# A change to a kernel

A Trainium2 kernel in raw Bass. Each change is traced through the code before it is run; then its result is given, and at the end why.

## The inputs

From the reference program:

~~~python
kernel_name = 'mk_cond_seq_d2_seqx_r8_97dd11'
~~~

The reference program's inputs, by name, type and shape:

~~~text
x: float32 [16, 128, 144]
cond_1152: float32 [16, 144]
L0_cond_W_qkv: float32 [144, 432]
L0_cond_b_qkv: float32 [432]
L0_cond_W_proj: float32 [144, 144]
L0_cond_b_proj: float32 [144]
L0_cond_W_fc1: float32 [144, 576]
L0_cond_b_fc1: float32 [576]
L0_cond_W_fc2: float32 [576, 144]
L0_cond_b_fc2: float32 [144]
L0_cond_W_ada: float32 [144, 864]
L0_cond_b_ada: float32 [864]
L1_cond_P: float32 [144, 64]
L1_cond_W: float32 [2016, 144]
L1_cond_b: float32 [2016]
~~~

## The kernel

This version passes the check below. Parts that the changes do not touch are left out, as marked.

~~~python
from contextlib import ExitStack
from math import factorial
import concourse.bass as bass
from concourse import mybir
ALU = mybir.AluOpType
ACT = mybir.ActivationFunctionType
AX = mybir.AxisListType
F32 = mybir.dt.float32
BF16 = mybir.dt.bfloat16
I32 = mybir.dt.int32
class Links:
    def __init__(self, eng, sem, apart=None):
        self.eng, self.sem, self.base, self.n, self.apart = eng, sem, 0, 0, apart
    def link(self, ins):
        self.n += 1
        ins.then_inc(self.sem, 1)
        wait(self.eng, self.sem, self.base + self.n, self.apart)
    def mark(self, ins):
        self.n += 1
        ins.then_inc(self.sem, 1)
        return self.n
    def need(self, mark):
        wait(self.eng, self.sem, self.base + mark, self.apart)
    def paired(self, body, per, first, loop_first, loop_last, last):
        for b in range(first, loop_first):
            body(b, b % 2)
        if loop_last < loop_first:
# ... lines 28 to 35 left out
        self.n += per * (loop_last - loop_first + 1)
        for b in range(loop_last + 1, last + 1):
            body(b, b % 2)
def wait(eng, sem, value, apart=None):
    if isinstance(value, int) and value <= 0:
        return
    eng.wait_ge(sem, value)
    if apart is not None and not isinstance(value, int):
        eng.sem_inc(apart, 1)
def adaln_block_then_rotation(nc, x, cond, W_qkv, b_qkv, W_proj, b_proj, W_fc1, b_fc1, W_fc2, b_fc2,
                              W_ada, b_ada, P, W, bvec, gates_dram, out):
    B, L, C = x.shape
    H = 16
    D = C // H
    FF = W_fc1.shape[1]
    RD = P.shape[1]
    NSK = W.shape[0]
    EPS = 1e-6
    SCALE = float(D) ** -0.5
    C1, C2 = 128, C - 128
    K2 = C2 + 1
    SL = 32
    NC = B // 2
    FK = FF // 128
    FR = FF - 128 * FK
    NQ = B // 4
    WP = 126
    WK = NSK // WP
    N_ID, N_FILL, N_STACK = 7, 11, 4
    VS, VO = 48, 16
    SQ = 4
    DEG = 12
    THETA = 1.58
    XSQ = 12
    assert B >= 12 and DEG == 12 and L == 128 and NSK == RD * (RD - 1) // 2 and WP * WK == NSK and B % 2 == 0
    with ExitStack() as ctx:
        def sb(name, shape, dt=F32):
            return ctx.enter_context(nc.sbuf_tensor(name, shape, dt))
        def sem(name):
            return ctx.enter_context(nc.semaphore(name))
        banks = ctx.enter_context(nc.psum_tensor("banks", [128, 8, 512], F32))
# ... lines 77 to 113 left out
        QT, QM = sb("QT", [128, 4, 128]), sb("QM", [128, 4, 128])
        KT = [sb(f"KT{p}", [128, 4, 128]) for p in range(3)]
        V = [sb(f"V{p}", [128, H, VS]) for p in range(3)]
        E = sb("E", [128, 2, 4, 2, 128])
        Osb = sb("Osb", [128, 256])
        rsum = sb("rsum", [128, H])
        ON = sb("ON", [128, C])
# ... lines 121 to 135 left out
        ET = sb("ET", [RD, 2, RD])
        PT = sb("PT", [RD, C])
        Z = sb("Z", [128, 3 * RD])
# ... lines 139 to 159 left out
        s_ldc, s_lda, s_ldb, s_ldq, s_ldp, s_ldm, s_ldP = (
            sem(n) for n in ("s_ldc", "s_lda", "s_ldb", "s_ldq", "s_ldp", "s_ldm", "s_ldP"))
        s_ldx = [sem(f"s_ldx{n}") for n in range(4)]
        s_ldw = [sem(f"s_ldw{n}") for n in range(4)]
        s_win, s_sP, k_pool, k_stack = sem("s_win"), sem("s_sP"), sem("k_pool"), sem("k_stack")
# ... lines 165 to 173 left out
        s_Bs, s_Np, s_N, s_ev, s_od, s_high, s_Y, s_X, s_Xp, s_xsp, s_xs, s_xd, s_R, s_Bm, s_fro = (
            sem(n) for n in ("s_Bs", "s_Np", "s_N", "s_ev", "s_od", "s_high", "s_Y", "s_X", "s_Xp", "s_xsp", "s_xs", "s_xd", "s_R", "s_Bm", "s_fro"))
        s_Gp, s_Z, s_var1, s_rstd1, s_var2, s_rstd2 = (
            sem(n) for n in ("s_Gp", "s_Z", "s_var1", "s_rstd1", "s_var2", "s_rstd2"))
        (s_xn, s_xnT, s_hT, s_qkv, s_stk, s_V, s_kT, s_KT, s_qT, s_QT, s_S, s_max, s_qmT, s_qz, s_QM, s_ST, s_E, s_pv, s_O, s_Ot,
         s_on, s_OnT, s_oT, s_proj, s_pr, s_x1, s_st1) = (
# ... lines 180 to 189 left out
        def main_bank(b):
            return bank[2] if b < 4 else bank[7]
        def rest_bank(b):
            return bank[3] if b < 4 else bank[6]
        s_rep, s_repP, s_mod2r = (sem(n) for n in ("s_rep", "s_repP", "s_mod2r"))
        def within(b, first, last):
            return not isinstance(b, int) or first <= b <= last
        def normalizing(b):
            return within(b, -2, B - 3)
        def prepares(b):
            return within(b, -1, B - 2)
        def scoring(b):
            return within(b, 0, B - 1)
        def weighing(b):
            return within(b, 1, B)
        def closing(b):
            return within(b, 2, B + 1)
        FIRST = 3
        STEPS = {}
# ... lines 209 to 213 left out
        def columns_left(k):
            return slice(k + 1, RD + k + 1), slice(2 * RD + k, 3 * RD)
        def only(b, step):
            return isinstance(b, int) and b == step
        ENTRIES, MATRIX, POWER, HALVES, ODD, SQUARE = 2, 5, 7, 10, 11, 12
        def power(b):
            return isinstance(b, int) and POWER <= b < POWER + 3
        def squaring(b):
            return isinstance(b, int) and SQUARE <= b < SQUARE + SQ
        def scored(n):
            return banks[:, 0:4, 0:256]
        block = ctx.enter_context(nc.Block())
        @block.sync
        def _(sp):
# ... lines 228 to 230 left out
            def load_x(n):
                sp.dma_start(x_all[:, 4 * n:4 * n + 4, :], xv[:, 4 * n:4 * n + 4, :]).then_inc(s_ldx[n], 16)
            load_x(0)
            for p in range(2):
# ... lines 235 to 270 left out
            def store(n):
                sp.wait_ge(m_out, n + 1)
                sp.dma_start(out[2 * n:2 * n + 2, :, :].rearrange("b t c -> t b c"),
                             x_all[:, 2 * n:2 * n + 2, :]).then_inc(s_out, 16)
            for n in range(B // 2):
                store(n)
            sp.wait_ge(s_out, 16 * (B // 2))
        @block.gpsimd
        def _(pool):
            lk = Links(pool, o_pool, s_apart[0])
            link = lk.link
            made = {}
            def make(ins, done):
                made[done] = made.get(done, 0) + 1
                ins.then_inc(done, 1)
                pool.wait_ge(done, made[done])
            def diagonal(t, own=slice(0, 128)):
                size = t.shape[1]
                make(nc.gpsimd.affine_select(out=t, in_=zeros[own, 0:size], compare_op=ALU.not_equal, fill=1.0,
                                             base=0, pattern=[[-1, size]], channel_multiplier=1), k_id)
            def below_diagonal(t, own, fill):
                make(nc.gpsimd.affine_select(out=t, in_=zeros[own, 0:RD], compare_op=ALU.is_ge, fill=fill,
                                             base=0, pattern=[[1, RD]], channel_multiplier=-1), k_id)
            lo, hi = slice(0, 64), slice(64, 128)
            make(nc.gpsimd.memset(zeros[:, :], 0.0), k_zero)
            make(nc.gpsimd.memset(wqkv2[:, :], 0.0), k_pad)
            make(nc.gpsimd.memset(wfc1b[:, :], 0.0), k_pad)
            diagonal(ident[:, :])
            for own in (lo, hi):
                diagonal(eye2[own, :], own)
            for own in (lo, hi):
                below_diagonal(negmask[own, :], own, -1.0)
            for own in (lo, hi):
                make(nc.gpsimd.affine_select(out=upper[own, :], in_=zeros[own, 0:RD], compare_op=ALU.is_ge, fill=1.0,
                                             base=0, pattern=[[-1, RD]], channel_multiplier=1), k_id)
            assert made[k_id] == N_ID
            for t, value in ((hT2, 1.0), (qstk[0], 0.0), (qstk[1], 0.0), (kstk, 0.0), (V[0], 0.0), (V[1], 0.0), (V[2], 0.0),
                             (wskT2, 0.0)):
                nc.gpsimd.memset(t[...], value).then_inc(k_pool, 1)
            pool.wait_ge(k_pool, 7)
            nc.gpsimd.memset(kstk[:, :, D:D + 1], 1.0).then_inc(k_stack, 1)
            for p in range(3):
                nc.gpsimd.memset(V[p][:, :, VO + D:VO + D + 1], 1.0).then_inc(k_stack, 1)
            def inverse_roots(first, last, seen, n, done):
                wait(pool, seen, n, s_apart[0])
                var = mv[:, first:last, 1:2].rearrange("p b a -> p (b a)")
                link(nc.gpsimd.tensor_scalar(rstd[:, first:last], var, EPS, None, ALU.add))
                nc.gpsimd.tensor_tensor(rstd[:, first:last], rstd[:, first:last], mhalf[:, first:last],
                                        ALU.pow).then_inc(done, 1)
            pool.wait_ge(k_fill, 3)
            inverse_roots(0, 4, s_var1, 1, s_rstd1)
            def square_root(k):
                wait(pool, s_Gstep, k + 1)
                at = slice(k, k + 1)
                link(nc.gpsimd.tensor_tensor(root[:, at], rec[:, at], mhalf[:, 0:1], ALU.pow))
                nc.gpsimd.tensor_tensor(nroot2[:, at], root[:, at], mtwo[:, :], ALU.mult).then_inc(s_root, 1)
            def masked_column(k):
                wait(pool, s_Bstep, k)
                nc.gpsimd.tensor_tensor(zm[:, :], Z[:, k + 2 * RD:k + 2 * RD + 1], negmask[:, k:k + 1],
                                        ALU.mult).then_inc(s_zm, 1)
            def column_cleared(b):
                pool.wait_ge(s_qmT, b + 1)
                nc.gpsimd.memset(qstk[b % 2][:, :, D:D + 1], 0.0).then_inc(s_qz, 1)
            def added(b):
                pool.wait_ge(s_pr, b + 1)
                nc.gpsimd.tensor_tensor(x_all[:, b, :], x_all[:, b, :], tmp[:, :], ALU.add).then_inc(s_x1, 1)
            def scales_of_U():
                pool.wait_ge(s_Bstep, RD - 1)
                nc.gpsimd.tensor_tensor(dG[:, :], Z[:, 0:RD], eye2[:, :], ALU.mult).then_inc(s_diag, 1)
                nc.gpsimd.tensor_tensor(dB[:, :], Z[:, 2 * RD:3 * RD], eye2[:, :], ALU.mult).then_inc(s_diag, 1)
                pool.wait_ge(s_dred, 2)
                link(nc.gpsimd.tensor_tensor(usc[:, 2:3], usc[:, 0:1], mhalf[:, 0:1], ALU.pow))
                link(nc.gpsimd.tensor_scalar(usc[:, 3:4], usc[:, 1:2], 0.0, -2.0, ALU.is_ge, ALU.mult))
                nc.gpsimd.tensor_scalar(usc[:, 0:1], usc[:, 3:4], 1.0, usc[:, 2:3], ALU.add, ALU.mult).then_inc(s_usc, 1)
            def attention(b):
                for q in range(4):
                    if q == 0 and within(b, 3, B + 1):
                        added(b - 3)
                    if STEPS.get((b, q), RD) < RD - 1:
                        square_root(STEPS[b, q])
                        masked_column(STEPS[b, q])
                    if q == 3 and 0 <= b < 3:
                        inverse_roots(4 * b + 4, 4 * b + 8, s_var1, b + 2, s_rstd1)
                    if q == 1 and b in (8, 12, 16):
                        inverse_roots(b - 8, b - 4, s_var2, b // 4 - 1, s_rstd2)
                    if q == 0 and within(b, 1, B - 2):
                        column_cleared(b - 1)
                    if q == 3 and b == B + 1:
                        added(B - 1)
                    if q == 1 and b == B:
                        scales_of_U()
            for k in range(FIRST):
                square_root(k)
                masked_column(k)
            for b in range(0, B + 2):
                attention(b)
            inverse_roots(B - 4, B, s_var2, 4, s_rstd2)
            pool.wait_ge(s_gld, 16)
            pool.wait_ge(s_ldm, 16 * (7 + 2 * FK))
            pool.wait_ge(s_R, 1)
            gb = Dm[:, :, :].rearrange("p c n -> p (c n)")[:, 0:C]
            for b in range(B):
                wait(pool, m_x1b, b)
                nc.gpsimd.tensor_tensor(gb, bfc2[:, :], gates[:, b, C:2 * C], ALU.mult).then_inc(m_gb, 1)
                pool.wait_ge(m_gb, b + 1)
                pool.wait_ge(m_xn, 2 * b + 2)
                nc.gpsimd.tensor_tensor(x_all[:, b, :], x_all[:, b, :], gb, ALU.add).then_inc(m_x1b, 1)
        @block.scalar
        def _(act):
            lk = Links(act, o_act)
            link = lk.link
            act.dma_start(wada1[:, :], W_ada[0:C1, :]).then_inc(s_lda, 16)
            act.dma_start(wada2[0:C2, :], W_ada[C1:C, :]).then_inc(s_lda, 16)
            act.dma_start(wada2[C2:K2, :], b_ada.rearrange("(a n) -> a n", a=1)).then_inc(s_lda, 16)
            act.wait_ge(s_ldc, 16)
            nc.scalar.activation(sexp[:, :], cond_sb[:, :], ACT.Exp, scale=-1.0).then_inc(s_sil, 1)
            act.dma_start(wqkv1[:, :], W_qkv[0:C1, :]).then_inc(s_ldq, 16)
            act.wait_ge(k_pad, 1)
            act.dma_start(wqkv2[0:C2, :], W_qkv[C1:C, :]).then_inc(s_ldq, 16)
            act.dma_start(wqkv2[C2:K2, :], b_qkv.rearrange("(a n) -> a n", a=1)).then_inc(s_ldq, 16)
            def generator_weights(n):
                act.wait_ge(s_wTp, n + 1)
                nc.scalar.activation(wskT1[:, 504 * n:504 * n + 504], bank[2 * (n % 2)][:, 0:504], ACT.Copy).then_inc(s_wTd1, 1)
            def evacuated(M, bk, seen, n, done):
                act.wait_ge(seen, n)
                nc.scalar.activation(M[:, :, :].rearrange("p c n -> p (c n)"), bank[bk][:, :], ACT.Copy).then_inc(done, 1)
            def generator_entries(n):
                act.wait_ge(s_vP, n + 1)
                nc.scalar.activation(v[:, 1 + 504 * n:505 + 504 * n], bank[5 - n % 2][0:B, 0:504], ACT.Copy).then_inc(s_v, 1)
            def modulated(b):
                act.wait_ge(s_xnT, b + 1)
                wait(act, s_qkv, b)
                for t, m, n in ((hT1[:, :], mod1, C1), (hT2[0:C2, :], mod2, C2)):
                    nc.scalar.activation(t, bank[4][0:n, (0 if n == C1 else 128):(128 if n == C1 else 256)], ACT.Identity,
                                         bias=m[:, 0, b:b + 1], scale=m[:, 1, b:b + 1]).then_inc(s_hT, 1)
            def modulated_main(b):
                act.wait_ge(m_xnT, b + 1)
                wait(act, m_fc1, b // 4 - 1)
                nc.scalar.activation(hT1q[b // 4 % 2][:, 128 * (b % 4):128 * (b % 4) + 128], main_bank(b)[:, 0:128], ACT.Identity,
                                     bias=mod1[:, 2, b:b + 1], scale=mod1[:, 3, b:b + 1]).then_inc(m_hT, 1)
            def keys_copied(b):
                act.wait_ge(s_kT, b + 1)
                wait(act, s_ST, 2 * b - 4)
                nc.scalar.activation(KT[b % 3][:, :, :].rearrange("p j t -> p (j t)"), bank[5], ACT.Copy).then_inc(s_KT, 1)
            def queries_copied(b):
                act.wait_ge(s_qT, b + 1)
                wait(act, s_S, 2 * b)
                nc.scalar.activation(QT[:, :, :].rearrange("p j t -> p (j t)"), bank[4], ACT.Copy).then_inc(s_QT, 1)
            def queries_again(b):
                act.wait_ge(s_qmT, b + 1)
                wait(act, s_ST, 2 * b)
                nc.scalar.activation(QM[:, :, :].rearrange("p j t -> p (j t)"), bank[5], ACT.Copy).then_inc(s_QM, 1)
            def stacked(b):
                act.wait_ge(s_qkv, b + 1)
                wait(act, s_qmT, b - 1)
                wait(act, s_kT, b)
                def per_head(which):
                    return bank[4][:, C * which:C * which + C].rearrange("p (h d) -> p h d", h=H)
                nc.scalar.activation(qstk[b % 2][:, :, 0:D], per_head(0), ACT.Copy, scale=SCALE).then_inc(s_stk, 1)
                nc.scalar.activation(kstk[:, :, 0:D], per_head(1), ACT.Copy).then_inc(s_stk, 1)
                wait(act, s_pv, 2 * b - 4)
                nc.scalar.activation(V[b % 3][:, :, VO:VO + D], per_head(2), ACT.Copy).then_inc(s_V, 1)
            def exponentials(b, g):
                act.wait_ge(s_ST, 2 * b + g + 1)
                wait(act, s_pv, 2 * b - 1 + g)
                nc.scalar.activation(E[:, g, :, :, :].rearrange("p r j t -> p r (j t)"), scored(g), ACT.Exp).then_inc(s_E, 1)
            def attention(b):
# ... lines 438 to 458 left out
                if power(b):
                    evacuated((N1, N2, N3)[b - POWER], 5, s_Np, b - POWER + 1, s_N)
                if squaring(b):
                    evacuated(Xm, 5, s_Xp, b - SQUARE + 1, s_X)
# ... lines 463 to 474 left out
            modulated(0)
            act.wait_ge(k_stack, N_STACK)
            stacked(0)
            keys_copied(0)
            queries_copied(0)
            for n in range(4):
                generator_weights(n)
            for b in range(0, B + 2):
                attention(b)
            def gelu(Q, k):
                if k == FK:
                    act.wait_ge(m_f4, Q + 1)
                    wait(act, m_fc2, 4 * (Q - 1))
                    nc.scalar.activation(gTl[Q % 2][:, :], bank[4][:, 0:256], ACT.Gelu_apprx_tanh).then_inc(m_gT, 1)
                else:
                    act.wait_ge(m_fc1, Q + 1)
                    nc.scalar.activation(gT[Q % 2][:, k, :], bank[k][:, :], ACT.Gelu_apprx_tanh).then_inc(m_gT, 1)
            def x2T_evacuated(Q):
                act.wait_ge(m_x2T, Q + 1)
                wait(act, m_z, Q)
                nc.scalar.activation(xT1q[:, :], bank[0][:, :], ACT.Copy).then_inc(m_xT, 1)
            def z_evacuated(Q):
                act.wait_ge(m_z, Q + 1)
                wait(act, m_rot, Q)
                nc.scalar.activation(zq[:, :], bank[2][:, 0:256], ACT.Copy).then_inc(m_zT, 1)
            for Q in range(NQ):
                for j in range(4):
                    if Q + 1 < NQ:
                        modulated_main(4 * Q + 4 + j)
                    if j == 0:
                        gelu(Q, FK)
                for k in range(FK):
                    gelu(Q, k)
            for Q in range(NQ):
                x2T_evacuated(Q)
                z_evacuated(Q)
        @block.vector
        def _(dve):
            lk = Links(dve, o_dve)
            link = lk.link
            TT, TS, STT = nc.vector.tensor_tensor, nc.vector.tensor_scalar, nc.vector.scalar_tensor_tensor
            def flat(t):
                return t[:, :, :].rearrange("p c n -> p (c n)")
            def fill(t, value):
                nc.vector.memset(t, value).then_inc(k_fill, 1)
            fill(sT2[:, :], 1.0)
            fill(mhalf[:, :], -0.5)
            fill(mtwo[:, :], -2.0)
            fill(v[:, 0:1], 0.0)
            fill(wfc2b[:, :, :], 0.0)
            fill(wproj2[:, :], 0.0)
            fill(ones[:, :], 1.0)
            fill(A0[:, :, :], 0.0)
            for p in range(2):
                fill(halves[64 * p:64 * p + 64, 0:128], 0.0)
            fill(oT2[:, :], 1.0)
            for i in range(XSQ):
                lk.mark(nc.vector.memset(limit[:, i:i + 1], 2 * (THETA * 2 ** (SQ + i)) ** 2))
                lk.mark(nc.vector.memset(halving[:, i:i + 1], 0.5 ** (i + 1)))
            dve.wait_ge(k_fill, N_FILL)
            for p in range(2):
                ins = nc.vector.memset(halves[64 * p:64 * p + 64, 64 * p:64 * p + 64], 1.0)
                lk.mark(ins) if p == 0 else link(ins)
            dve.wait_ge(s_sil, 1)
            link(TS(sexp[:, :], sexp[:, :], 1.0, None, ALU.add))
            link(nc.vector.reciprocal(sexp[:, :], sexp[:, :]))
            TT(sil[:, :], cond_sb[:, :], sexp[:, :], ALU.mult).then_inc(s_sil, 1)
            dve.wait_ge(s_sTp, 1)
            nc.vector.tensor_copy(sT1[:, :], bank[6][0:C1, 0:B]).then_inc(s_sT, 1)
            nc.vector.tensor_copy(sT2[0:C2, :], bank[6][0:C2, B:2 * B]).then_inc(s_sT, 1)
            def gram_copied():
                dve.wait_ge(k_id, N_ID)
                dve.wait_ge(s_Gp, 1)
                nc.vector.tensor_copy(Z[:, 0:RD], bank[7][:, 0:RD]).then_inc(s_Z, 1)
                nc.vector.tensor_copy(Z[:, 2 * RD:3 * RD], bank[7][:, RD:2 * RD]).then_inc(s_Z, 1)
                nc.vector.tensor_copy(Z[:, RD:2 * RD], eye2[:, :]).then_inc(s_Z, 1)
                nc.vector.tensor_copy(PT[:, :], bank[7][0:RD, 2 * RD:2 * RD + C]).then_inc(s_Z, 1)
            def moments(n):
                dve.wait_ge(s_ldx[n], 16)
                for b in range(4 * n, 4 * n + 4):
                    ins = nc.vector.bn_stats(stats[:, b, :], x_all[:, b, :])
                link(ins)
                for b in range(4 * n, 4 * n + 4):
                    ins = nc.vector.bn_aggr(mv[:, b, :], stats[:, b, :])
                ins.then_inc(s_var1, 1)
            def modulations(half, src):
                dve.wait_ge(s_adaP, half + 1)
                for m, n, o in ((mod1, C1, 0), (mod2, C2, 2 * B)):
                    nc.vector.tensor_copy(m[:, 2 * half, :], src[0:n, o:o + B]).then_inc(s_mod, 1)
                    TS(m[:, 2 * half + 1, :], src[0:n, o + B:o + 2 * B], 1.0, None, ALU.add).then_inc(s_mod, 1)
            def gates_copied():
                dve.wait_ge(s_adaP, 3)
                nc.vector.tensor_copy(gates_sb[:, :], bank[3][0:B, 128:128 + 2 * C]).then_inc(s_gsb, 1)
            def conditions_by_parity():
                dve.wait_ge(s_sT, 2)
                for to, t in ((sP1, sT1), (sP2, sT2)):
                    nc.vector.tensor_copy(to[:, :, :], t[:, :].rearrange("k (c p) -> k p c", p=2)).then_inc(s_sP, 1)
            def generator_weights(n):
                dve.wait_ge(s_wTp, n + 1)
                dve.wait_ge(k_pool, 8)
                nc.vector.tensor_copy(wskT2[0:C2, 504 * n:504 * n + 504],
                                      bank[1 + 2 * (n % 2)][0:C2, 0:504]).then_inc(s_wTd2, 1)
            def identities():
                link(nc.vector.tensor_copy(eye8[:, :, :], eye2[:, :].rearrange("p (a n) -> p a n", a=1).to_broadcast([128, 8, RD])))
            def triangles():
                dve.wait_ge(s_win, 16 * (RD - 1))
                TT(A0[:, :, :], A0[:, :, :], upper[:, :].rearrange("p (a n) -> p a n", a=1).to_broadcast([128, NC, RD]),
                   ALU.mult).then_inc(s_L, 1)
            def generator(part):
                if part == 0:
                    dve.wait_ge(s_LTp, 1)
                    TT(flat(Bm), bank[5], flat(A0), ALU.subtract).then_inc(s_Bm, 1)
                if part == 1:
                    dve.wait_ge(s_Bm, 1)
                    link(TT(flat(A0), flat(Bm), flat(Bm), ALU.mult))
                if part == 2:
                    nc.vector.tensor_reduce(rowsq[:, :], A0[:, :, :], AX.X, ALU.add).then_inc(s_rsq, 1)
            eye_c = eye2[:, :].rearrange("p (a n) -> p a n", a=1).to_broadcast([128, NC, RD])
            def scaled(part):
                def each(t):
                    return t[:, :].rearrange("p (a i) -> p a i", a=1).to_broadcast([128, NC, XSQ])
                if part == 0:
                    dve.wait_ge(s_frp, 1)
                    nc.vector.tensor_copy(fro[:, :], bank[5][:, 0:NC]).then_inc(s_fro, 1)
                    dve.wait_ge(s_fro, 1)
                    link(TT(over[:, :, :], fro[:, :].rearrange("p (c a) -> p c a", a=1).to_broadcast([128, NC, XSQ]),
                            each(limit), ALU.is_gt))
                if part == 1:
                    link(TT(over[:, :, :], over[:, :, :], each(halving), ALU.mult))
                    link(nc.vector.tensor_reduce(nsc[:, :], over[:, :, :], AX.X, ALU.add))
                if part == 2:
                    link(TS(nsc[:, :], nsc[:, :], -(0.5 ** SQ), 0.5 ** SQ, ALU.mult, ALU.add))
                    TT(Bm[:, :, :], Bm[:, :, :], nsc[:, :].rearrange("p (c a) -> p c a", a=1).to_broadcast([128, NC, RD]),
                       ALU.mult).then_inc(s_Bs, 1)
            def even(j):
                return (-1) ** j / factorial(2 * j)
            def odd(j):
                return (-1) ** j / factorial(2 * j + 1)
            def first_power(part):
                dve.wait_ge(s_N, 1)
                if part == 0:
                    STT(flat(evenL), flat(N1), even(1), flat(eye8), ALU.mult, ALU.add).then_inc(s_ev, 1)
                if part == 1:
                    STT(flat(oddL), flat(N1), odd(1), flat(eye8), ALU.mult, ALU.add).then_inc(s_od, 1)
                if part == 2:
                    STT(flat(evenH), flat(N1), even(4) / even(3), flat(eye8), ALU.mult, ALU.add).then_inc(s_ev, 1)
                if part == 3:
                    STT(flat(oddH), flat(N1), odd(4) / odd(3), flat(eye8), ALU.mult, ALU.add).then_inc(s_od, 1)
            def second_power(part):
                dve.wait_ge(s_N, 2)
                dve.wait_ge(s_ev, 2)
                dve.wait_ge(s_od, 2)
                if part == 0:
                    STT(flat(evenL), flat(N2), even(2), flat(evenL), ALU.mult, ALU.add).then_inc(s_ev, 1)
                if part == 1:
                    STT(flat(oddL), flat(N2), odd(2), flat(oddL), ALU.mult, ALU.add).then_inc(s_od, 1)
                if part == 2:
                    STT(flat(evenH), flat(N2), even(5) / even(3), flat(evenH), ALU.mult, ALU.add).then_inc(s_ev, 1)
                if part == 3:
                    STT(flat(oddH), flat(N2), odd(5) / odd(3), flat(oddH), ALU.mult, ALU.add).then_inc(s_od, 1)
            def third_power():
                dve.wait_ge(s_N, 3)
                dve.wait_ge(s_ev, 4)
                STT(flat(evenH), flat(N3), even(6) / even(3), flat(evenH), ALU.mult, ALU.add).then_inc(s_ev, 1)
            def halves_joined(part):
                dve.wait_ge(s_high, 1)
                dve.wait_ge(s_od, 4)
                if part == 0:
                    STT(flat(evenL), bank[5], even(3), flat(evenL), ALU.mult, ALU.add).then_inc(s_ev, 1)
                if part == 1:
                    STT(flat(oddL), bank[4], odd(3), flat(oddL), ALU.mult, ALU.add).then_inc(s_od, 1)
            def exponential(part):
                dve.wait_ge(s_high, 2)
                dve.wait_ge(s_ev, 6)
                if part == 0:
                    TT(flat(Ym), flat(evenL), bank[5], ALU.add).then_inc(s_Y, 1)
                if part == 1:
                    TT(flat(Xm), flat(evenL), bank[5], ALU.subtract).then_inc(s_X, 1)
            def replicas(part):
                if part == 0:
                    lk.mark(nc.vector.memset(xrq[:, :, :, :], 0.0))
                    link(nc.vector.memset(rep[:, :, :], 0.0))
                    return
                nc.vector.tensor_copy(rep[:, :, 0:C2], ident[0:C2, 0:C2].rearrange("p (a n) -> p a n", a=1)
                                      .to_broadcast([C2, FK, C2])).then_inc(s_rep, 1)
                nc.vector.tensor_reduce(onerow[:, :], ident[:, C2:128:32], AX.X, ALU.add).then_inc(s_rep, 1)
                for j in range(4):
                    ins = nc.vector.tensor_reduce(group[:, j:j + 1], ident[:, 32 * j + 32 - C2:32 * j + 32], AX.X, ALU.add)
                link(ins)
            def any_over(part):
                dve.wait_ge(s_rep, 2)
                dve.wait_ge(s_repP, 1)
                dve.wait_ge(s_anyp, 1)
                if part == 0:
                    TS(mod2r[:, 0, :], bank[4][:, 32:32 + B], onerow[:, :], None, ALU.add).then_inc(s_mod2r, 1)
                    nc.vector.tensor_copy(mod2r[:, 1, :], bank[4][:, 32 + B:32 + 2 * B]).then_inc(s_mod2r, 1)
                    return
                link(nc.vector.tensor_reduce(nsc[0:32, 0:1], bank[4][0:32, NC:2 * NC], AX.X, ALU.add))
                nc.vector.tensor_copy(flag[0:1, 0:1], nsc[0:1, 0:1]).then_inc(s_flag, 1)
# ... lines 674 to 696 left out
            def normalized(b):
                wait(dve, s_xnT, b)
                dve.wait_ge(s_rstd1, b // 4 + 1)
                TS(xn[:, :], x_all[:, b, :], mv[:, b, 0:1], rstd[:, b:b + 1], ALU.subtract, ALU.mult).then_inc(s_xn, 1)
            def normalized_again(b):
                wait(dve, m_xnT, b - 3)
                dve.wait_ge(s_rstd2, b // 4 + 1)
                TS(xnq[:, b % 4, :], x_all[:, b, 0:C1], mv[:, b, 0:1], rstd[:, b:b + 1],
                   ALU.subtract, ALU.mult).then_inc(m_xn, 1)
                TS(xrq[:, b % 4, :, 0:C2], x_all[:, b:b + 1, C1:C].to_broadcast([128, FK, C2]), mv[:, b, 0:1], rstd[:, b:b + 1],
                   ALU.subtract, ALU.mult).then_inc(m_xn, 1)
            def modulated_rest(b):
                dve.wait_ge(m_xnT, b + 1)
                wait(dve, m_fc1, b // 4 - 1)
                TS(hT2q[b // 4 % 2][:, 128 * (b % 4):128 * (b % 4) + 128], rest_bank(b)[:, 0:128], mod2r[:, 1, b:b + 1],
                   mod2r[:, 0, b:b + 1], ALU.mult, ALU.add).then_inc(m_h2, 1)
            def eliminations(k):
                G, B = k < RD - 1, k > 0
# ... lines 715 to 732 left out
                    got_pivot = lk.mark(STT(w[:, :], cB[:, :], root[:, j], bkk, ALU.add, ALU.subtract))
                if G:
                    lk.need(got_cG)
                    cols = columns_left(k)[0]
                    STT(Z[:, cols], bank[7][:, cols], cG[:, kk], Z[:, cols], ALU.mult, ALU.add).then_inc(s_Gstep, 1)
                if B:
                    lk.need(got_pivot)
                    link(nc.vector.reciprocal(w[:, :], w[:, :]))
                    link(STT(cB[:, :], c[:, :], w[:, :], cG[:, j], ALU.mult, ALU.add))
                    cols = columns_left(k)[1]
                    STT(Z[:, cols], bank[7][:, cols], cB[:, :], Z[:, cols], ALU.mult, ALU.add).then_inc(s_Bstep, 1)
            def gated(b):
                dve.wait_ge(s_proj, b + 1)
                wait(dve, s_x1, b)
                TT(tmp[:, :], bank[6][:, 256:256 + C], gates[:, b, 0:C], ALU.mult).then_inc(s_pr, 1)
            def statistics(b):
                dve.wait_ge(s_x1, b + 1)
                nc.vector.bn_stats(stats[:, b, :], x_all[:, b, :]).then_inc(s_st1, 1)
            def divided(b):
                dve.wait_ge(s_Ot, b + 1)
                wait(dve, s_OnT, b)
                slots = bank[7][:, 256:512].rearrange("p (h s) -> p h s", h=H)
                link(nc.vector.reciprocal(rsum[:, :].rearrange("p (h a) -> p h a", a=1), slots[:, :, D:D + 1]))
                TT(ON[:, :].rearrange("p (h d) -> p h d", h=H), slots[:, :, 0:D],
                   rsum[:, :].rearrange("p (h a) -> p h a", a=1).to_broadcast([128, H, D]), ALU.mult).then_inc(s_on, 1)
            def variances(first, last):
                dve.wait_ge(s_st1, last)
                for b in range(first, last):
                    ins = nc.vector.bn_aggr(mv[:, b, :], stats[:, b, :])
                ins.then_inc(s_var2, 1)
            def transposed_E():
                dve.wait_ge(s_ETp, 1)
                for p in range(2):
                    nc.vector.tensor_copy(ET[:, p, :], bank[4][0:RD, 512 - RD:512]).then_inc(s_ET, 1)
                dve.wait_ge(s_diag, 2)
                nc.vector.tensor_reduce(usc[:, 0:1], dG[:, :], AX.X, ALU.add).then_inc(s_dred, 1)
                nc.vector.tensor_reduce(usc[:, 1:2], dB[:, :], AX.X, ALU.add).then_inc(s_dred, 1)
            def scaled_UT():
                dve.wait_ge(s_UTp, 1)
                dve.wait_ge(s_usc, 1)
                TS(UT[:, :], bank[4][:, 0:C], usc[:, 0:1], None, ALU.mult).then_inc(s_UT, 1)
                TS(UTr[:, :, :], bank[4][0:RD, C - 32:C].rearrange("p (a n) -> p a n", a=1).to_broadcast([RD, 4, 32]),
                   usc[0:RD, 0:1], None, ALU.mult).then_inc(s_UT, 1)
            def U_copied():
                dve.wait_ge(s_Up, 1)
                nc.vector.tensor_copy(U1[:, :], bank[4][:, 0:RD]).then_inc(s_U, 1)
                for j in range(4):
                    TS(U2m[:, j, :], bank[4][:, RD:2 * RD], group[:, j:j + 1], None, ALU.mult).then_inc(s_U, 1)
            def maximum(b, g):
                dve.wait_ge(s_S, 2 * b + g + 1)
                wait(dve, s_qmT, b - 1)
                nc.vector.tensor_reduce(qstk[b % 2][:, 8 * g:8 * g + 8, D:D + 1].rearrange("p (j r) a -> p r (j a)", r=4),
                                        scored(g).rearrange("p r (j m) -> p r j m", j=2),
                                        AX.X, ALU.max, negate=True).then_inc(s_max, 1)
            def attention(b):
                for q in range(4):
                    if scoring(b) and q % 2 == 0:
                        maximum(b, q // 2)
                    if q == 2 and b == MATRIX:
                        generator(0)
                    if q == 2 and b == MATRIX + 1:
                        scaled(0)
                    if q == 2 and b == HALVES:
                        halves_joined(0)
                    if q == 2 and b == ODD:
                        exponential(0)
                        exponential(1)
                    if (b, q) in STEPS:
                        eliminations(STEPS[b, q])
                    if q == 1 and within(b, 3, B + 1):
                        statistics(b - 3)
                    if q == 1 and b == B + 1:
                        modulated_rest(0)
                    if q == 1 and closing(b):
                        divided(b - 2)
                    if q == 1 and b == B + 1:
                        modulated_rest(1)
                    if q == 2 and normalizing(b):
                        normalized(b + 2)
                    if q == 3 and b == B + 1:
                        modulated_rest(2)
                    if q == 3 and closing(b):
                        gated(b - 2)
                    if q == 3 and b == B + 1:
                        statistics(B - 1)
                    if q == 0 and b == B:
                        transposed_E()
                    if q == 1 and b == B:
                        scaled_UT()
                    if q == 3 and b == B:
                        U_copied()
                        dve.wait_ge(s_mod2r, 2)
                        for j in range(4):
                            normalized_again(j)
                    if q == 2 and b == B + 1:
                        more_squarings_then_R()
                    if q == 3 and b in (7, 11, 15):
                        variances(b - 7, b - 3)
                    if q == 3 and b == B + 1:
                        variances(B - 4, B)
                        modulated_rest(3)
                    if b == POWER + 1:
                        first_power(q)
                    if b == POWER + 2:
                        second_power(q)
                    if q == 0 and b == HALVES:
                        third_power()
                    if q == 3 and b == HALVES:
                        halves_joined(1)
                    if q == 1 and 0 <= b < 3:
                        moments(b + 1)
                    if q == 3 and b == 1:
                        identities()
                    if q == 2 and b == 2:
                        replicas(0)
                    if q == 3 and b == 2:
                        replicas(1)
                    if q == 3 and b == MATRIX - 1:
                        triangles()
                    if q == 3 and b == MATRIX:
                        generator(1)
                    if q == 0 and b == MATRIX + 1:
                        generator(2)
                    if q == 3 and b == MATRIX + 1:
                        scaled(1)
                    if q == 0 and b == POWER:
                        scaled(2)
                    if q >= 2 and b == POWER:
                        any_over(q - 2)
                    if q == 3 and b == 1:
                        dve.wait_ge(s_gld, 16)
            moments(0)
            modulations(0, bank[6])
            gram_copied()
            normalized(0)
            modulations(1, bank[3])
            eliminations(0)
            gates_copied()
            normalized(1)
            conditions_by_parity()
            generator_weights(0)
            eliminations(1)
            generator_weights(1)
            generator_weights(2)
            eliminations(2)
            generator_weights(3)
            for b in range(0, B + 2):
                attention(b)
            def products_evacuated():
                dve.wait_ge(s_Mp, 1)
                for n in range(4):
                    nc.vector.tensor_copy(M_all[:, 2 * n:2 * n + 2, :].rearrange("p s c -> p (s c)"),
                                          bank[n][:, 0:2 * C]).then_inc(s_M, 1)
            def x2_made(b):
                dve.wait_ge(m_fc2, b + 1)
                TT(tmp[:, :], bank[5 + b % 2][:, 0:C], gates[:, b, C:2 * C], ALU.mult).then_inc(m_tmp, 1)
                dve.wait_ge(m_tmp, b + 1)
                dve.wait_ge(m_x1b, b + 1)
                TT(x_all[:, b, :], tmp[:, :], x_all[:, b, :], ALU.add).then_inc(m_x2, 1)
                dve.wait_ge(m_x2, b + 1)
                nc.vector.tensor_copy(x2r[:, b // 4, b % 4, :], x_all[:, b, C - 32:C]).then_inc(m_x2r, 1)
            def x2T_rest_evacuated(Q):
                dve.wait_ge(m_x2T, Q + 1)
                wait(dve, m_z, Q)
                nc.vector.tensor_copy(xT2q[:, :], bank[1][:, 0:128]).then_inc(m_xT2, 1)
            def rotated_added(Q):
                dve.wait_ge(m_rot, Q + 1)
                for n in range(2):
                    two = x_all[:, 4 * Q + 2 * n:4 * Q + 2 * n + 2, :].rearrange("p b c -> p (b c)")
                    TT(two, two, bank[3 + n][:, 0:2 * C], ALU.add).then_inc(m_out, 1)
            products_evacuated()
            for Q in range(NQ):
                if Q + 1 < NQ:
                    if Q == 0:
                        for j in range(4):
                            normalized_again(4 + j)
                    for j in range(4):
                        modulated_rest(4 * Q + 4 + j)
                if Q + 2 < NQ:
                    for j in range(2):
                        normalized_again(4 * Q + 8 + j)
                for j in range(4):
                    if Q >= 1:
                        x2_made(4 * Q - 4 + j)
                    if Q + 2 < NQ and j < 2:
                        normalized_again(4 * Q + 10 + j)
            for j in range(4):
                x2_made(4 * NQ - 4 + j)
                if j == 0:
                    x2T_rest_evacuated(0)
                if j == 1:
                    x2T_rest_evacuated(1)
                if j == 2:
                    rotated_added(0)
                    x2T_rest_evacuated(2)
            rotated_added(1)
            x2T_rest_evacuated(3)
            rotated_added(2)
            rotated_added(3)
        @block.tensor
        def _(pe):
            mm = nc.tensor.matmul
            pe.wait_ge(k_id, N_ID)
            def twice(t):
                return t.rearrange("p a n -> p (a n)")
            def gram():
                pe.wait_ge(s_ldP, 64)
                mm(bank[7][:, 0:RD], twice(p1[:, :, :]), p1[:, 0, :], start=True, stop=False)
                mm(bank[7][:, 0:RD], twice(p2[:, :, :]), p2[:, 0, :], start=False, stop=True)
                mm(bank[7][:, RD:2 * RD], twice(p1[0:RD, :, :]), ident[0:RD, 0:RD], start=True, stop=True)
                mm(bank[7][0:RD, 2 * RD:2 * RD + C1], p1[:, 0, :], ident[:, :], start=True, stop=True)
                mm(bank[7][0:RD, 2 * RD + C1:2 * RD + C], p2[:, 0, :], ident[0:C2, 0:C2], start=True, stop=True).then_inc(s_Gp, 1)
# ... lines 945 to 959 left out
            def modulations(dst, kinds):
                pe.wait_ge(s_sT, 2)
                pe.wait_ge(s_lda, 48)
                for kind, col in enumerate(kinds):
                    for o, c0, n in ((0, 0, C1), (2 * B, C1, C2)):
                        cols = slice(col * C + c0, col * C + c0 + n)
                        to = dst[0:n, o + B * kind:o + B * kind + B]
                        mm(to, wada1[:, cols], sT1[:, :], start=True, stop=False)
                        ins = mm(to, wada2[:, cols], sT2[0:K2, :], start=False, stop=True)
                ins.then_inc(s_adaP, 1)
            def gate_rows():
                pe.wait_ge(s_mod, 8)
                for n, col in enumerate((2, 5)):
                    dst = bank[3][0:B, 128 + C * n:128 + C * n + C]
                    mm(dst, sT1[:, :], wada1[:, col * C:col * C + C], start=True, stop=False)
                    ins = mm(dst, sT2[0:K2, :], wada2[:, col * C:col * C + C], start=False, stop=True)
                ins.then_inc(s_adaP, 1)
            def generator_entries(n):
                dst = bank[5 - n % 2][0:B, 0:504]
                pe.wait_ge(s_sP, 2)
                mm(dst, sP1[:, :, :].rearrange("k p c -> k (p c)"), wskT1[:, 504 * n:504 * n + 504], start=True, stop=False)
                mm(dst, sP2[:, :, :].rearrange("k p c -> k (p c)"), wskT2[:, 504 * n:504 * n + 504], start=False, stop=True).then_inc(s_vP, 1)
            def both(c):
                for p in range(2):
                    yield slice(64 * p, 64 * p + 64), slice(RD * c, RD * c + RD)
            def product(bk, lhs, rhs):
                for c in range(NC):
                    for own, cols in both(c):
                        ins = mm(bank[bk][own, cols], lhs[own, c, :], rhs[own, c, :], start=True, stop=True)
                return ins
            def matrices_T(M, bk, done):
                for c in range(NC):
                    for own, cols in both(c):
                        ins = mm(bank[bk][own, cols], M[own, c, :], eye2[own, :], start=True, stop=True)
                ins.then_inc(done, 1)
            def powers(b):
                if b == POWER:
                    pe.wait_ge(s_Bs, 1)
                else:
                    pe.wait_ge(s_N, b - POWER)
                pe.wait_ge(s_KT, b + 2)
                product(5, *((Bm, Bm), (N1, N1), (N2, N1))[b - POWER]).then_inc(s_Np, 1)
            def high_halves(b):
                pe.wait_ge(s_N, 3)
                pe.wait_ge(s_ev, 5)
                pe.wait_ge(s_od, 4)
                pe.wait_ge(s_KT, b + 2)
                pe.wait_ge(s_QT, b + 2)
                product(4, N3, oddH)
                product(5, N3, evenH).then_inc(s_high, 1)
            def odd_part(b):
                pe.wait_ge(s_od, 5)
                pe.wait_ge(s_ev, 6)
                pe.wait_ge(s_KT, b + 2)
                product(5, Bm, oddL).then_inc(s_high, 1)
            def squared(b):
                pe.wait_ge(s_X, b - SQUARE + 1)
                pe.wait_ge(s_Y, b - SQUARE + 1)
                pe.wait_ge(s_KT, min(b + 2, B))
                pe.wait_ge(s_QT, min(b + 2, B))
                product(5, Ym, Xm)
                product(4, Xm, Ym).then_inc(s_Xp, 1)
            def norms(b):
                pe.wait_ge(s_rsq, 1)
                pe.wait_ge(s_KT, b + 2)
                mm(bank[5][:, 0:NC], halves[:, :], rowsq[:, :], start=True, stop=True).then_inc(s_frp, 1)
            def any_and_replicas(b):
                pe.wait_ge(s_Bs, 1)
                pe.wait_ge(s_QT, b + 2)
                pe.wait_ge(s_rep, 1)
                pe.wait_ge(s_mod, 4)
                mm(bank[4][:, 32:32 + 2 * B], rep[:, :, :].rearrange("p a n -> p (a n)"),
                   mod2[:, 2:4, :].rearrange("p k b -> p (k b)"), start=True, stop=True).then_inc(s_repP, 1)
                mm(bank[4][0:32, NC:2 * NC], ones[:, :], over[:, :, 0], start=True, stop=True).then_inc(s_anyp, 1)
            def generator_stage(b):
# ... lines 1035 to 1044 left out
                if b == MATRIX + 1:
                    norms(b)
                if b == POWER:
                    any_and_replicas(b)
                if power(b):
                    powers(b)
                if b == HALVES:
                    high_halves(b)
                if b == ODD:
# ... lines 1054 to 1056 left out
            def bank5_read(b):
# ... lines 1058 to 1064 left out
                if power(b):
                    pe.wait_ge(s_N, b - POWER + 1)
                if b == HALVES:
                    pe.wait_ge(s_ev, 6)
                if b == ODD:
# ... lines 1070 to 1073 left out
            def bank4_read(b):
                wait(pe, s_QT, min(b + 2, B))
                if 0 <= b < ENTRIES:
                    pe.wait_ge(s_v, 2 * b + 2)
                if b == POWER:
                    pe.wait_ge(s_mod2r, 2)
                    pe.wait_ge(s_flag, 1)
                if b == HALVES:
                    pe.wait_ge(s_od, 5)
                if squaring(b):
                    pe.wait_ge(s_Y, b - SQUARE + 2)
            def inputs_T(b):
                pe.wait_ge(s_xn, b + 1)
                pe.transpose(bank[4][:, 0:128], xn[:, 0:C1], ident[:, :])
                pe.transpose(bank[4][0:C2, 128:256], xn[:, C1:C], ident[:, :]).then_inc(s_xnT, 1)
            def transposed_again(b):
                pe.wait_ge(m_xn, 2 * b + 2)
                wait(pe, m_hT, b)
                wait(pe, m_h2, b)
                if b >= 12:
                    pe.wait_ge(m_tmp, b // 4 * 4 - 8)
                pe.transpose(main_bank(b)[:, 0:128], xnq[:, b % 4, :], ident[:, :])
                pe.transpose(rest_bank(b)[:, 0:128], xrq[:, b % 4, :, :].rearrange("p a n -> p (a n)"), ident[:, :]).then_inc(m_xnT, 1)
            def qkv(b):
                pe.wait_ge(s_hT, 2 * b + 2)
                mm(bank[4][:, 0:3 * C], hT1[:, :], wqkv1[:, :], start=True, stop=False)
                mm(bank[4][:, 0:3 * C], hT2[:, :], wqkv2[:, :], start=False, stop=True).then_inc(s_qkv, 1)
            def stack_T(dst, stack, done):
                for j in range(4):
                    ins = pe.transpose(dst[:, 128 * j:128 * j + 128], stack[:, 4 * j:4 * j + 4, :].rearrange("p h s -> p (h s)"),
                                       ident[:, :])
                ins.then_inc(done, 1)
            def keys_T(b):
                pe.wait_ge(s_stk, 2 * b + 2)
                wait(pe, s_QM, b - 1)
                stack_T(bank[5], kstk, s_kT)
            def queries_T(b):
                pe.wait_ge(s_stk, 2 * b + 2)
                pe.wait_ge(s_V, b + 1)
                wait(pe, s_qz, b - 1)
                stack_T(bank[4], qstk[b % 2], s_qT)
            def queries_again_T(b):
                pe.wait_ge(s_max, 2 * b + 2)
                stack_T(bank[5], qstk[b % 2], s_qmT)
# ... lines 1118 to 1141 left out
            def values(b, g):
# ... lines 1143 to 1149 left out
                for p in range(2):
                    for i in range(4):
                        own, cols = slice(32 * i, 32 * i + 32), slice(128 * g, 128 * g + 128)
                        first = VS * (8 * g + 2 * i + p) + (0 if p else VO)
                        ins = mm(bank[6][own, cols], weights[:, first:first + 32], E[:, g, 2 * (i % 2) + p, i // 2, :],
                                 start=(p == 0), stop=(p == 1))
                ins.then_inc(s_pv, 1)
            def heads_back(b):
                pe.wait_ge(s_O, b + 1)
                wait(pe, s_pr, b)
                for n in range(2):
                    cols = slice(128 * n, 128 * n + 128)
                    ins = pe.transpose(bank[7][:, 256 + 128 * n:384 + 128 * n], Osb[:, cols], ident[:, :])
                ins.then_inc(s_Ot, 1)
            def normalized_T(b):
                pe.wait_ge(s_on, b + 1)
                pe.transpose(bank[5][:, 0:128], ON[:, 0:C1], ident[:, :])
                pe.transpose(bank[5][0:C2, 128:256], ON[:, C1:C], ident[:, :]).then_inc(s_OnT, 1)
            def projection(b):
                pe.wait_ge(s_oT, 2 * b + 2)
                mm(bank[6][:, 256:256 + C], oT1[:, :], wproj1[:, :], start=True, stop=False)
                mm(bank[6][:, 256:256 + C], oT2[:, :], wproj2[:, :], start=False, stop=True).then_inc(s_proj, 1)
# ... lines 1172 to 1181 left out
            def rows_read(k):
                wait(pe, s_Gstep, min(k, RD - 1))
                wait(pe, s_Bstep, k - 1)
# ... lines 1185 to 1318 left out
            def fc1_main(Q, k):
                wait(pe, m_gT, 5 * Q - 3 + k)
                mm(bank[k][:, :], wfc1a[:, 128 * k:128 * k + 128], hT1q[Q % 2][:, :], start=True, stop=False)
            def fc1_rest(Q):
                for k in range(FK):
                    rows = slice(32 * k, 32 * k + K2)
                    ins = mm(bank[k][:, :], wfc1r[rows, :], hT2q[Q % 2][rows, :], start=False, stop=True)
                ins.then_inc(m_fc1, 1)
# ... lines 1327 to 1395 left out
def paired(eng, body, *steps):
    Links(eng, None).paired(body, 0, *steps)
_INS = ["x", "cond_1152", "L0_cond_W_qkv", "L0_cond_b_qkv", "L0_cond_W_proj", "L0_cond_b_proj", "L0_cond_W_fc1",
        "L0_cond_b_fc1", "L0_cond_W_fc2", "L0_cond_b_fc2", "L0_cond_W_ada", "L0_cond_b_ada", "L1_cond_P", "L1_cond_W",
        "L1_cond_b"]
def kernel(**inputs):
# ... lines 1402 to 1407 left out
    for name in _INS:
        a = _np.ascontiguousarray(inputs[name])
        arrays[f"in_{name}_dram"] = a
        args.append(nc.dram_tensor(f"in_{name}_dram", a.shape, _mybir.dt.from_np(a.dtype), kind="ExternalInput").ap())
    B, L, C = inputs["x"].shape
    args.append(nc.dram_tensor("gates_dram", (B, 2 * C), _mybir.dt.float32, kind="Internal").ap())
    args.append(nc.dram_tensor("out_dram", (B, L, C), _mybir.dt.float32, kind="ExternalOutput").ap())
# ... lines 1415 to 1418 left out
~~~

## The check

Each version is built for the chip and then run in the instruction-level simulator with its race detector on. The run must end, and the outputs must be finite and agree with the reference within bounds. A version can fail by a data race, a semaphore race, a deadlock, NaN or inf, wrong values, a read of memory that it has not written, or a refusal by the build. The simulator fills memory that was never written with NaN and refuses most reads of bytes that still belong to an earlier tile.

## Change 1, to the kernel above

~~~diff
--- before.py
+++ after.py
@@ -349,8 +349,8 @@
                     if STEPS.get((b, q), RD) < RD - 1:
                         square_root(STEPS[b, q])
                         masked_column(STEPS[b, q])
-                    if q == 3 and 0 <= b < 3:
-                        inverse_roots(4 * b + 4, 4 * b + 8, s_var1, b + 2, s_rstd1)
+                    if q == 3 and b in (1, 5, 9):
+                        inverse_roots(b + 3, b + 7, s_var1, b + 4, s_rstd1)
                     if q == 1 and b in (8, 12, 16):
                         inverse_roots(b - 8, b - 4, s_var2, b // 4 - 1, s_rstd2)
                     if q == 0 and within(b, 1, B - 2):
@@ -549,12 +549,12 @@
                 nc.vector.tensor_copy(Z[:, 2 * RD:3 * RD], bank[7][:, RD:2 * RD]).then_inc(s_Z, 1)
                 nc.vector.tensor_copy(Z[:, RD:2 * RD], eye2[:, :]).then_inc(s_Z, 1)
                 nc.vector.tensor_copy(PT[:, :], bank[7][0:RD, 2 * RD:2 * RD + C]).then_inc(s_Z, 1)
-            def moments(n):
-                dve.wait_ge(s_ldx[n], 16)
-                for b in range(4 * n, 4 * n + 4):
+            def moments(first, last):
+                dve.wait_ge(s_ldx[first // 4], 16)
+                for b in range(first, last):
                     ins = nc.vector.bn_stats(stats[:, b, :], x_all[:, b, :])
                 link(ins)
-                for b in range(4 * n, 4 * n + 4):
+                for b in range(first, last):
                     ins = nc.vector.bn_aggr(mv[:, b, :], stats[:, b, :])
                 ins.then_inc(s_var1, 1)
             def modulations(half, src):
@@ -807,6 +807,11 @@
                         divided(b - 2)
                     if q == 1 and b == B + 1:
                         modulated_rest(1)
+                    if q == 2 and b == POWER:
+                        any_over(0)
+                        any_over(1)
+                    if q == 2 and b == HALVES:
+                        halves_joined(1)
                     if q == 2 and normalizing(b):
                         normalized(b + 2)
                     if q == 3 and b == B + 1:
@@ -837,15 +842,15 @@
                         second_power(q)
                     if q == 0 and b == HALVES:
                         third_power()
-                    if q == 3 and b == HALVES:
-                        halves_joined(1)
-                    if q == 1 and 0 <= b < 3:
-                        moments(b + 1)
+                    if q == 3 and b < 2:
+                        moments(2 * b + 4, 2 * b + 6)
+                    if q == 3 and 2 <= b < 10:
+                        moments(b + 6, b + 7)
                     if q == 3 and b == 1:
                         identities()
-                    if q == 2 and b == 2:
+                    if q == 2 and b == 3:
                         replicas(0)
-                    if q == 3 and b == 2:
+                    if q == 2 and b == 4:
                         replicas(1)
                     if q == 3 and b == MATRIX - 1:
                         triangles()
@@ -857,11 +862,9 @@
                         scaled(1)
                     if q == 0 and b == POWER:
                         scaled(2)
-                    if q >= 2 and b == POWER:
-                        any_over(q - 2)
                     if q == 3 and b == 1:
                         dve.wait_ge(s_gld, 16)
-            moments(0)
+            moments(0, 4)
             modulations(0, bank[6])
             gram_copied()
             normalized(0)
~~~

### Trace

1. The diff, in order.
 - Pool `attention`: the rstd1 call moves from b = 0, 1, 2 to b = 1, 5, 9, with rows `b + 3..b + 7` and wait value `b + 4` on `s_var1`. It touches `mv`, `rstd`, `s_var1`, `s_rstd1`.
 - DVE `moments(first, last)`: arbitrary row range, semaphore `s_ldx[first // 4]`, one `s_var1` increment per call. It touches `x_all`, `stats`, `mv`.
 - DVE q == 2: both `any_over` parts at b == POWER, and `halves_joined(1)` at b == HALVES, placed before `normalized`. They touch banks 4 and 5, `mod2r`, `flag`, `oddL`.
 - DVE q == 3: `moments(2 * b + 4, 2 * b + 6)` for b < 2 and `moments(b + 6, b + 7)` for 2 <= b < 10. The old `halves_joined(1)` and `moments(b + 1)` calls go.
 - `replicas(0)` moves from b = 2 to b = 3 and `replicas(1)` from (2, q 3) to (4, q 2). They touch `rep`, `xrq`, `onerow`, `group`.
 - The late `any_over(q - 2)` calls go, and the first call becomes `moments(0, 4)`.

2. Row ranges on Pool. B is taken as 16: there are four `s_ldx` semaphores of four rows each, and the tail call is `inverse_roots(B - 4, B, s_var2, 4, s_rstd2)`. At b = 1 the rows are 4..8, at b = 5 they are 8..12, at b = 9 they are 12..16. With the early `inverse_roots(0, 4, s_var1, 1, s_rstd1)`, all sixteen rows are covered once, and `s_rstd1` would rise 1, 2, 3, 4 as before. The ranges are consistent with `dve.wait_ge(s_rstd1, b // 4 + 1)`.

3. Increments of `s_var1`. In `moments` the only such line is `ins.then_inc(s_var1, 1)` on the last `bn_aggr`; `link(ins)` increments `o_dve`. `variances` increments `s_var2`. By hand:
 - `moments(0, 4)` before the loop: 1.
 - b = 0: `moments(4, 6)`: 2.
 - b = 1: `moments(6, 8)`: 3.
 - b = 2: `moments(8, 9)`: 4.
 - b = 3: `moments(9, 10)`: 5.
 - b = 5: `moments(11, 12)`: 7.
 - b = 7: `moments(13, 14)`: 9.
 - b = 9: `moments(15, 16)`: 11, the last.

 Rows 4..8 are therefore complete at 3, rows 8..12 at 7 and rows 12..16 at 11.

4. Waits on `s_var1`. Pool runs `wait(pool, seen, n, s_apart[0])` with the integer `b + 4`, which becomes a plain `wait_ge`. At b = 1 the value is 5, at b = 5 it is 9, at b = 9 it is 13. Each is two more than the rows need. Is 13 reachable? The count of step 3 ends at 11, so no printed increment meets it.

5. Does something stop before 13? Take the b = 1 wait, for 5. The fifth increment comes from DVE at b = 3, q == 3. Before that, in DVE's b = 2 at q == 2, stands `if q == 2 and normalizing(b): normalized(b + 2)`. `normalizing(2)` is `within(2, -2, 13)`, true, so `normalized(4)` runs. It executes `dve.wait_ge(s_rstd1, 4 // 4 + 1)`, that is 2.
 - The second `s_rstd1` increment is the closing `ALU.pow` of Pool's b = 1 call, after the wait for `s_var1` >= 5.
 - DVE at b = 2, q == 2 has issued `moments(0, 4)`, `moments(4, 6)` and `moments(6, 8)`, so `s_var1` is 3. `moments(8, 9)` comes at q == 3 of b = 2, behind the waiting `normalized(4)`.

 Pool waits for 5 while DVE holds at 3 for Pool. The Trainium skill's architecture overview says each engine has its own instruction stream and engines synchronize only through semaphores; its PSUM page calls the VectorE queue strict FIFO. DVE therefore cannot take `moments(8, 9)` ahead of the held instruction. The cycle is closed.

6. Could another source lift `s_var1` or `s_rstd1`? `s_rstd1` appears in `inverse_roots(0, 4, ...)` and the b in (1, 5, 9) call. The left-out stretches of DVE code are the middle of `eliminations` and `more_squarings_then_R`, and the parts of the scalar, tensor and sync programs. Those bodies concern the rotation, attention and loads. The passing code's counts, one increment per `moments` call against waits of 1, 2, 3, 4, agree with the printed lines alone, so an unseen extra increment of `s_var1` would have let a wait pass before its moments were done.

7. Does DVE reach b = 2, q == 2? b = 0 runs `normalized(2)` and b = 1 runs `normalized(3)`; both need `s_rstd1` >= 1, which the early call supplies. Pool reaches b = 1, q == 3 only after `square_root` and `masked_column` steps, whose DVE halves are issued in the same order. If Pool or DVE stops earlier, it still cannot pass this point.

8. `moments` itself. `s_ldx[first // 4]` is index 1 for 4 and 6, 2 for 8 to 11, 3 for 12 to 15: right for the rows. `link` orders the last `bn_stats` before `bn_aggr`, also with a single row. `added(b - 3)` writes `x_all` rows at b = 3 and later, while `moments(b + 6, b + 7)` reads rows ahead of it; for b = 9 it reads row 15 against a written row 6. No overlap.

9. Moved `any_over`. Its waits travel inside it: `s_rep` 2, `s_repP` 1, `s_anyp` 1. PE's `any_and_replicas` needs `s_Bs`, given by `scaled(2)` at b == POWER, q == 0, ahead of q == 2. `bank4_read` still waits `s_mod2r` 2 and `s_flag` 1. The exact place of the PE call is in a left-out part of `attention`; whether it depends on `normalized(b + 2)` is not shown.

10. Moved `halves_joined(1)`. It waits `s_high` 1 and `s_od` 4, and writes `oddL` with `s_od` becoming 5, which `odd_part` and `bank4_read` wait for. `third_power` at q == 0 precedes it. The order with `halves_joined(0)` at the same q is kept, and the two write different tensors.

11. Moved `replicas`. Part 0 zeroes `xrq` and `rep` at b = 3 and links; part 1 writes `rep` at b = 4. The readers are `any_and_replicas` at b = 7, behind `s_rep` 1, and `normalized_again` at b = B. Both come later.

12. Weighing. The shifted places of steps 8 to 11 show no fault in the printed lines. The wait value `b + 4` makes a cycle at DVE's b = 2 and Pool's b = 1 on every schedule, and even without it 13 exceeds the total of 11. The forecast is a deadlock: Pool held on `s_var1` >= 5 and DVE held on `s_rstd1` >= 2.

Verdict before the run: it deadlocks (chance of passing: 2 in 100).

### Result

The version deadlocked.

~~~text
DeadlockException: Deadlock detected!
simulate(): machine quiescent with 35 timeline(s) still parked — deadlock:
  core 0 I-1848: parked on SemWait { wait: SyncWait { sync_type: semaphore, id: 200, ant_name: Some("s_zm"), wait_mode: sem_ge_imm, wait_value: Some(12), wait_reg: None }, receive_overhead_ns: 7 }
  core 0 I-220: parked on SemWait { wait: SyncWait { sync_type: semaphore, id: 234, ant_name: Some("m_out"), wait_mode: sem_ge_imm, wait_value: Some(1), wait_reg: None }, receive_overhead_ns: 0 }
  core 0 I-358: parked on SemWait { wait: SyncWait { sync_type: semaphore, id: 169, ant_name: Some("s_var1"), wait_mode: sem_ge_imm, wait_value: Some(5), wait_reg: None }, receive_overhead_ns: 35 }
[cut]
~~~

## Trying a fix

Steps 3 to 5 found this: the parked `s_var1` wait for 5 is Pool's at b = 1. The repair must supply the counts of step 3, 3, 7 and 11, which is `b + 2`; the shown waits for `s_zm` and `m_out` likely follow. The message is cut.

~~~diff
--- before.py
+++ after.py
@@ -351,5 +351,5 @@
                         masked_column(STEPS[b, q])
                     if q == 3 and b in (1, 5, 9):
-                        inverse_roots(b + 3, b + 7, s_var1, b + 4, s_rstd1)
+                        inverse_roots(b + 3, b + 7, s_var1, b + 2, s_rstd1)
                     if q == 1 and b in (8, 12, 16):
                         inverse_roots(b - 8, b - 4, s_var2, b // 4 - 1, s_rstd2)
~~~

At b = 1, 5 and 9 the waits become 3, 7 and 11, each met by DVE's `moments` at q == 3 of the same b. That precedes `normalized(4)`, `normalized(8)` and `normalized(12)`, one step later at q == 2, so the cycle opens and all rows are complete. The remaining risk is a fault hidden behind the deadlock, in the moved `any_over`, `halves_joined` or `replicas`, whose tensor-engine counterparts are partly left out. Their printed waits hold, so a pass is expected. Chance of passing: 91 in 100.

The patched version passed the check.

The run confirms that the waits for 3, 7 and 11 open the cycle and that no other fault stops this version in the simulator; it was not run on a chip. The patch cures the fault, adds no order beyond complete rows and gives up no part of the change. The moved `any_over`, `halves_joined(1)` and `replicas` passed together with it, so no run tested one alone.

## Why change 1 failed

A wait for a count must be met by increments that do not lie behind the waiter. Before the change each `moments` call covered four rows, so Pool's `b + 2` equalled the calls made. By the Trainium skill's architecture page, engines synchronize only through semaphores, and its page on hangs lists unsatisfiable waits as a cause, so a chip would hang too.

The trace in hindsight. Steps 3 to 5 decided it: the counts recount correctly.

Step 11 is false in "The readers are `any_and_replicas` at b = 7, behind `s_rep` 1, and `normalized_again`": `normalized_again` writes `xrq`, which `transposed_again` reads; `any_over` also reads `onerow`, and `U_copied` reads `group`. Step 1 is false in "They touch banks 4 and 5": both `any_over` parts and `halves_joined(1)` read `bank[4]` alone, and it is `halves_joined(0)`, which did not move, that reads `bank[5]`.

Step 12's "DVE held on `s_rstd1` >= 2" is not among the waits shown. `masked_column` raises `s_zm` three times before the loop and at most once per (b, q), so at most 3 + 8 = 11 times when Pool parks, and I-1848 waits for 12. The consumer is not printed; it likely stops DVE before `normalized(4)`, which closes the cycle earlier. Step 7 left room for this but rested on the unprinted `STEPS`. Step 9's open order on the tensor engine is settled for the simulator by the patched version, which keeps that move.

To carry over. When a producer is split into smaller calls that each raise a semaphore once, recount every consumer's wait value up to the last call that produces what the consumer reads, and check that the missing increment does not lie behind a wait on that consumer.
